# Broadcast of the row-maximum rows by DMA, a split operand copy, and a re-timed issue order within each slot

A Trainium2 kernel in raw Bass, reviewed for correctness before it was run.

## The reference

~~~python
import numpy as np
import jax
import jax.numpy as jnp
def _softmax(x, axis=-1):
    return jax.nn.softmax(x, axis=axis)
def _gelu(x):
    return jax.nn.gelu(x, approximate=True)
def _silu(x):
    return jax.nn.silu(x)
def _sigmoid(x):
    return jax.nn.sigmoid(x)
def _layernorm(x, axis=-1, eps=1e-05):
    m = jnp.mean(x, axis=axis, keepdims=True)
    v = jnp.var(x, axis=axis, keepdims=True)
    return (x - m) / jnp.sqrt(v + eps)
def _scatter_add(tgt, idx, src, axis=0):
    return tgt.at[idx].add(src)
def _segment_sum(src, seg, n):
    return jax.ops.segment_sum(src, seg, n)
kernel_name = 'mk_seq_preln_d1_jaxref_r4_24ad5a'
def setup_inputs(seed: int=0):
    np.random.seed(seed)
    _w = jnp.asarray
    def _L0_attn_setup():
        import jax, jax.numpy as jnp
        import numpy as np
        import math
        DIM = 256
        NUM_HEADS = 16
        HEAD_DIM = DIM // NUM_HEADS
        MAX_BIAS = 8.0
        SCALE = HEAD_DIM ** (-0.5)
        def _alibi_slopes(n):
            def pow2(n):
                start = 2.0 ** (-2.0 ** (-(math.log2(n) - 3)))
                return [start * start ** i for i in range(n)]
            if math.log2(n).is_integer():
                return pow2(n)
            c = 2 ** math.floor(math.log2(n))
            return pow2(c) + _alibi_slopes(2 * c)[0::2][:n - c]
        def _rotate_half(t):
            t1, t2 = jnp.split(t, 2, axis=-1)
            return jnp.concatenate([-t2, t1], axis=-1)
        key = jax.random.key(seed)
        k1, k2, k3, k4 = jax.random.split(key, 4)
        B, N, C = (2, 512, DIM)
        x = jax.random.normal(k1, (B, N, C), dtype=jnp.float32)
        qkv_w = jax.random.normal(k2, (3 * C, C), dtype=jnp.float32) * C ** (-0.5)
        proj_w = jax.random.normal(k3, (C, C), dtype=jnp.float32) * C ** (-0.5)
        proj_b = jax.random.normal(k4, (C,), dtype=jnp.float32) * 0.01
        slopes = jnp.asarray(np.array(_alibi_slopes(NUM_HEADS), dtype=np.float32))
        return {'x': x, 'qkv_w': qkv_w, 'proj_w': proj_w, 'proj_b': proj_b, 'slopes': slopes}
    _L0_attn_in = _L0_attn_setup()
    def _L0_ffn_setup():
        import jax, jax.numpy as jnp
        import numpy as np
        key = jax.random.key(seed)
        k1, k2, k3, k4, k5 = jax.random.split(key, 5)
        d_in, d_out, r = (256, 256, 32)
        x = jax.random.normal(k1, (8, 2048, d_in), dtype=jnp.float32)
        W = jax.random.normal(k2, (d_out, d_in), dtype=jnp.float32) * (1.0 / np.sqrt(d_in))
        b = jax.random.normal(k3, (d_out,), dtype=jnp.float32) * 0.01
        V_r = jax.random.normal(k4, (d_in, r), dtype=jnp.float32) * (1.0 / np.sqrt(d_in))
        C = jax.random.normal(k5, (d_out, r), dtype=jnp.float32) * (1.0 / np.sqrt(r))
        return {'x': x, 'W': W, 'b': b, 'V_r': V_r, 'C': C}
    _L0_ffn_in = _L0_ffn_setup()
    _d = {'L0_attn_x': _L0_attn_in['x'], 'L0_attn_qkv_w': _L0_attn_in['qkv_w'], 'L0_attn_proj_w': _L0_attn_in['proj_w'], 'L0_attn_proj_b': _L0_attn_in['proj_b'], 'L0_attn_slopes': _L0_attn_in['slopes'], 'L0_ffn_W': _L0_ffn_in['W'], 'L0_ffn_b': _L0_ffn_in['b'], 'L0_ffn_V_r': _L0_ffn_in['V_r'], 'L0_ffn_C': _L0_ffn_in['C']}
    _x0 = _d['L0_attn_x']
    _d['L0_attn_x'] = jax.random.normal(jax.random.fold_in(jax.random.key(seed), 1), (32, 512, 256), dtype=_x0.dtype)
    del _x0
    return _d
def reference(L0_attn_x, L0_attn_qkv_w, L0_attn_proj_w, L0_attn_proj_b, L0_attn_slopes, L0_ffn_W, L0_ffn_b, L0_ffn_V_r, L0_ffn_C):
    def _L0_attn_ref(x, qkv_w, proj_w, proj_b, slopes):
        import jax, jax.numpy as jnp
        import numpy as np
        import math
        DIM = 256
        NUM_HEADS = 16
        HEAD_DIM = DIM // NUM_HEADS
        MAX_BIAS = 8.0
        SCALE = HEAD_DIM ** (-0.5)
        def _alibi_slopes(n):
            def pow2(n):
                start = 2.0 ** (-2.0 ** (-(math.log2(n) - 3)))
                return [start * start ** i for i in range(n)]
            if math.log2(n).is_integer():
                return pow2(n)
            c = 2 ** math.floor(math.log2(n))
            return pow2(c) + _alibi_slopes(2 * c)[0::2][:n - c]
        def _rotate_half(t):
            t1, t2 = jnp.split(t, 2, axis=-1)
            return jnp.concatenate([-t2, t1], axis=-1)
        B, N, C = x.shape
        H, D = (NUM_HEADS, HEAD_DIM)
        qkv = (x @ qkv_w.T).reshape(B, N, 3, H, D).transpose(2, 0, 3, 1, 4)
        q, k, v = (qkv[0], qkv[1], qkv[2])
        inv_freq = 1.0 / 10000.0 ** (jnp.arange(0, D, 2, dtype=jnp.float32) / D)
        freqs = jnp.arange(N, dtype=jnp.float32)[:, None] * inv_freq[None, :]
        sin = jnp.tile(jnp.sin(freqs), (1, 2))
        cos = jnp.tile(jnp.cos(freqs), (1, 2))
        q = q * cos + _rotate_half(q) * sin
        k = k * cos + _rotate_half(k) * sin
        attn = jnp.einsum('bhqd,bhkd->bhqk', q, k) * SCALE
        pos = jnp.arange(N, dtype=jnp.float32)
        diff = pos[None, :] - pos[:, None]
        diff = jnp.where(diff > 0, 0.0, diff)
        alibi = diff[None, :, :] * slopes[:, None, None] * MAX_BIAS
        attn = attn + alibi[None]
        w = jax.nn.softmax(attn, axis=-1)
        out = jnp.einsum('bhqk,bhkd->bhqd', w, v)
        out = out.transpose(0, 2, 1, 3).reshape(B, N, C)
        return out @ proj_w.T + proj_b
    def _L0_ffn_ref(x, W, b, V_r, C):
        import jax, jax.numpy as jnp
        import numpy as np
        base = jnp.einsum('bsd,od->bso', x, W) + b
        correction = jnp.einsum('bsr,or->bso', jnp.einsum('bsd,dr->bsr', x, V_r), C)
        return base + correction
    x = L0_attn_x
    x = x + _L0_attn_ref(_layernorm(x, axis=-1), L0_attn_qkv_w, L0_attn_proj_w, L0_attn_proj_b, L0_attn_slopes)
    x = x + _L0_ffn_ref(_layernorm(x, axis=-1), L0_ffn_W, L0_ffn_b, L0_ffn_V_r, L0_ffn_C)
    return x
_drawn_inputs = setup_inputs
def setup_inputs(seed=0):
    import zlib
    import numpy as np
    out = dict(_drawn_inputs(seed))
    spreads = {}
    factors = {'L0_attn_proj_b': 6.307, 'L0_ffn_b': 8.0}
    for name, (base, spread) in spreads.items():
        noise = np.random.default_rng([zlib.crc32(name.encode()), seed]).standard_normal(out[name].shape)
        drawn = base * np.exp(spread * noise) if base else spread * noise
        out[name] = jnp.asarray(drawn.astype(out[name].dtype))
    for name, factor in factors.items():
        out[name] = (out[name] * factor).astype(out[name].dtype)
    return out
~~~

## The kernel before

This version passed the check below.

~~~python
from contextlib import ExitStack
import numpy as np
import concourse.bass as bass
from concourse import mybir
F32 = mybir.dt.float32
BF16 = mybir.dt.bfloat16
ALU = mybir.AluOpType
ACT = mybir.ActivationFunctionType
P = 128
NB, N, C = 32, 512, 256
H, D = 16, 16
T = N // P
KC = C // P
HG = 4
G = H // HG
R_LORA = 32
MAX_BIAS = 8.0
SCALE = float(D) ** -0.5
EPS = 1e-5
LOWEST = -3.0e38
QK_ROWS = 6 * D
M_ROW = QK_ROWS
BIAS_ROW = M_ROW + 2 * HG
U_W = N + (T - 1) * P
S_LOAD, S_STAT, S_NORM = -12, -10, -9
S_XT, S_G0, S_V = -8, -5, -6
S_U0 = -2
S_VCOPY0 = -2
S_MS0, S_E0, S_PV0, S_O0 = 5, 6, 7, 12
S_RES, S_RESB, S_F1, S_F2, S_LN2, S_F3, S_F4 = 20, 22, 25, 29, 31, 32, 33
SHIFT = -S_LOAD
SLOTS = H
T_BANKS = 3
DEPTH = 3
def shape_constants():
    f = np.float32
    inv_freq = (f(1.0) / np.power(f(10000.0), np.arange(0, D, 2, dtype=f) / f(D))).astype(f)
    freqs = (np.arange(N, dtype=f)[:, None] * inv_freq[None, :]).astype(f)
    sin, cos = np.sin(freqs.astype(np.float64)).astype(f), np.cos(freqs.astype(np.float64)).astype(f)
    def tile(a):
        return np.repeat(a.reshape(T, P, 1, -1), HG, axis=2).transpose(1, 0, 2, 3)
    rope_cos = tile(np.concatenate([cos, cos], 1)).reshape(P, -1)
    rope_sin = tile(np.concatenate([-sin, sin], 1)).reshape(P, -1)
    q = np.arange(P, dtype=f)[:, None]
    toep = np.minimum(np.arange(U_W, dtype=f)[None, :] - (U_W - N) - q, 0).astype(f)
    diag = np.minimum(q - np.arange(P, dtype=f)[None, :], 0).astype(f)
    rows = P - M_ROW
    kpat, qpat = np.zeros((rows, N), f), np.zeros((rows, N), f)
    kpick, qpick = np.zeros((rows, 4), f), np.zeros((rows, 4), f)
    tile_of, within = np.arange(N) // P, np.arange(N) % P
    kpat[0:2 * HG] = 1.0
    r = BIAS_ROW - M_ROW
    for j in range(T - 1):
        later, mine = (tile_of > j).astype(f), (tile_of == j).astype(f)
        for part in range(3):
            kpat[r], qpat[r] = mine, -later * (within + 1)
            kpick[r, part], qpick[r, 3] = 1, 1
            r += 1
        for part in range(3):
            kpat[r], qpat[r] = mine * (P - 1 - within), -later
            kpick[r, 3], qpick[r, part] = 1, 1
            r += 1
        if j < T - 2:
            for part in range(3):
                kpat[r], qpat[r] = mine, -later * P * (tile_of - j - 1)
                kpick[r, part], qpick[r, 3] = 1, 1
                r += 1
    assert r == rows
    mrow = np.zeros((rows, H), f)
    for h in range(H):
        mrow[2 * (h % HG):2 * (h % HG) + 2, h] = -1.0
    return {"rope_cos": rope_cos, "rope_sin": rope_sin, "toep": toep, "diag": diag,
            "pat": np.stack([qpat, kpat], 1).reshape(rows, -1), "pick": np.concatenate([qpick, kpick, mrow], 1),
            "ident": np.eye(P, dtype=f)}
class Batch:
    def __init__(self, i, d):
        self.i, self.d = i, d
    def before(self):
        return Batch(self.i, self.d + 1)
    def index(self):
        return self.i - self.d
class Event:
    def __init__(self, sem, per, step=1):
        self.sem, self.per, self.step = sem, per, step
    def mark(self, instruction):
        instruction.then_inc(self.sem, self.step)
    def wait(self, engine, b, k):
        rest = (k - b.d * self.per) * self.step
        if isinstance(b.i, int):
            value = b.i * self.per * self.step + rest
            if value > 0:
                engine.wait_ge(self.sem, value)
        else:
            engine.wait_ge(self.sem, b.i * (self.per * self.step) + rest)
class MiscBanks:
    BANKS = 2
    def __init__(self, full):
        self.full = full
        self.base, self.slope, self.n = 0, 0, 0
        self.first = 0
        self.emptied = []
    def fill(self, pe):
        if len(self.emptied) == self.BANKS:
            ev, b, k = self.emptied[0]
            ev.wait(pe, b, k)
        return (self.first + self.n) % self.BANKS
    def filled(self, matmul, ev, b, k):
        matmul.then_inc(self.full, 1)
        self.n += 1
        self.emptied = self.emptied[-(self.BANKS - 1):] + [(ev, b, k)]
        return self.n
    def wait_full(self, engine, b, unit):
        engine.wait_ge(self.full, b.i * self.slope + (self.base + unit) if self.slope else self.base + unit)
def layer(nc, x, qkv_w, proj_w, proj_b, slopes, w, wb, v_r, c_r, consts, out):
    pe, dve, act, pool, sp = nc.tensor, nc.vector, nc.scalar, nc.gpsimd, nc.sync
    ctx = ExitStack()
    with ctx:
        def sb(name, shape, dt=F32):
            return ctx.enter_context(nc.sbuf_tensor(name, shape, dt))
        def ps(name, shape, dt=F32):
            return ctx.enter_context(nc.psum_tensor(name, shape, dt))
        def sem(name):
            return ctx.enter_context(nc.semaphore(name))
        def event(name, per, step=1):
            return Event(sem(name), per, step)
        ident = sb("ident", [P, P])
        ident_b = sb("ident_b", [P, P], BF16)
        rope_cos = sb("rope_cos", [P, T * HG * D])
        rope_sin = sb("rope_sin", [P, T * HG * D])
        diag = sb("diag", [P, P])
        alibi = sb("alibi", [P, H, U_W])
        slope8 = sb("slope8", [P, H])
        wqkv_t = sb("wqkv_t", [P, KC, 3 * C])
        proj_t = sb("proj_t", [P, KC, C])
        ffn_t = sb("ffn_t", [P, KC, C])
        proj_bias = sb("proj_bias", [P, C])
        ffn_bias = sb("ffn_bias", [P, C])
        minus_half = sb("minus_half", [P, T])
        eps = sb("eps", [P, T])
        ones = sb("ones", [P, 1])
        x_in = sb("x_in", [P, T, C])
        stats = sb("stats", [P, 2, T, 6])
        mean_var = sb("mean_var", [P, 2, T, 2])
        var_eps = sb("var_eps", [P, 2, T])
        rstd = sb("rstd", [P, 2, T])
        x_hat = sb("x_hat", [P, T, C])
        xt = sb("xt", [P, KC, N])
        rope_a = sb("rope_a", [P, 2, T * HG * D])
        rope_b = sb("rope_b", [P, 2, T * HG * D])
        rest1 = sb("rest1", [P, 2, T * HG * D])
        qka = sb("qka", [P, 2, 2, T, HG, 6, D], BF16)
        at = sb("at", [P, H, 2, N], BF16)
        v_stage = sb("v_stage", [P, T, C])
        v_one = sb("v_one", [P, T, H, 32])
        row_max = sb("row_max", [P, 2, T, HG])
        max2 = sb("max2", [P, T, HG, 2], BF16)
        junk = sb("junk", [P, T, N], BF16)
        pt = sb("pt", [P, 2, T, N])
        o_sb = sb("o_sb", [P, HG, P])
        r_den = sb("r_den", [P, HG, T])
        attn = sb("attn", [P, T, C])
        attn_t = sb("attn_t", [P, KC, N])
        x_res = sb("x_res", [P, T, C])
        x1 = sb("x1", [P, T, C])
        x_hat2 = sb("x_hat2", [P, T, C])
        x2t = sb("x2t", [P, KC, N])
        y = sb("y", [P, T, C])
        ps_s = ps("ps_s", [P, 2, N])
        ps_t = ps("ps_t", [P, T_BANKS, N])
        ps_o = ps("ps_o", [P, HG, P])
        ps_misc = ps("ps_misc", [P, MiscBanks.BANKS, 512])
        s_ld = sem("s_ld")
        s_w = sem("s_w")
        wld = pt[:, 0, :, :].rearrange("p a b -> p (a b)")
        wq_nat = wld[:, 0:6 * C].rearrange("p (a c) -> p a c", a=6)
        wld2 = pt[:, 1, :, :].rearrange("p a b -> p (a b)")
        proj_nat = wld2[:, 0:512].rearrange("p (a c) -> p a c", a=2)
        w_nat = wld2[:, 512:1024].rearrange("p (a c) -> p a c", a=2)
        vr_nat = wld2[:, 1024:1088].rearrange("p (a c) -> p a c", a=2)
        cr_nat = wld2[:, 1088:1152].rearrange("p (a c) -> p a c", a=2)
        toep = y[:, :, :].rearrange("p a b -> p (a b)")
        pat = x1[M_ROW:P, :, :].rearrange("p a b -> p (a b)").rearrange("p (s n) -> p s n", s=2)
        pick = x_hat[M_ROW:P, 0, 0:8 + H]
        side = x_hat[M_ROW:P, 1, 0:2 * H].rearrange("p (s h) -> p s h", s=2)
        part = x_hat[M_ROW:P, 2, 0:5 * H].rearrange("p (s h) -> p s h", s=5)
        partb = junk[M_ROW:P, 0, 0:3 * H].rearrange("p (s h) -> p s h", s=3)
        vc_t = x_res[0:R_LORA, 0:2, :].rearrange("p a b -> p (a b)")
        loads = [
            (ident[:, :], consts["ident"]), (rope_cos[:, :], consts["rope_cos"]),
            (rope_sin[:, :], consts["rope_sin"]), (diag[:, :], consts["diag"]),
            (toep[:, 0:U_W], consts["toep"]), (pat, consts["pat"].rearrange("p (s n) -> p s n", s=2)),
            (pick, consts["pick"]),
            (wq_nat, qkv_w.rearrange("(a p) c -> p a c", p=P)),
            (proj_nat, proj_w.rearrange("(a p) c -> p a c", p=P)),
            (w_nat, w.rearrange("(a p) c -> p a c", p=P)),
            (vr_nat, v_r.rearrange("(a p) c -> p a c", p=P)),
            (cr_nat, c_r.rearrange("(a p) c -> p a c", p=P)),
            (slope8[:, :], slopes.partition_broadcast(P)),
            (proj_bias[:, :], proj_b.partition_broadcast(P)),
            (ffn_bias[:, :], wb.partition_broadcast(P)),
        ]
        for dst, src in loads:
            sp.dma_start(dst, src).then_inc(s_ld, 16)
        n_ld = 16 * len(loads)
        step = [0]
        def chain(engine, instruction):
            instruction.then_inc(s_w, 1)
            step[0] += 1
        def after_chain(engine):
            engine.wait_ge(s_w, step[0])
        dve.wait_ge(s_ld, n_ld)
        dve.memset(v_one[:, :, :, :], 1.0)
        dve.memset(ps_o[:, :, :], 0.0)
        dve.memset(minus_half[:, :], -0.5)
        dve.memset(eps[:, :], EPS)
        dve.memset(ones[:, :], 1.0)
        dve.tensor_copy(ident_b[:, :], ident[:, :])
        dve.tensor_scalar(wq_nat[:, 0:2, :], wq_nat[:, 0:2, :], SCALE, None, ALU.mult)
        chain(dve, dve.tensor_scalar(slope8[:, :], slope8[:, :], MAX_BIAS, None, ALU.mult))
        after_chain(dve)
        for h in range(H):
            ins = dve.tensor_scalar(alibi[:, h, :], toep[:, 0:U_W], slope8[:, h:h + 1], None, ALU.mult)
        chain(dve, ins)
        s8 = slope8[M_ROW:P, :]
        chain(dve, dve.tensor_copy(partb[:, 0, :], s8)); after_chain(dve)
        chain(dve, dve.tensor_tensor(part[:, 3, :], s8, partb[:, 0, :], ALU.subtract)); after_chain(dve)
        chain(dve, dve.tensor_copy(partb[:, 1, :], part[:, 3, :])); after_chain(dve)
        chain(dve, dve.tensor_tensor(part[:, 4, :], part[:, 3, :], partb[:, 1, :], ALU.subtract)); after_chain(dve)
        chain(dve, dve.tensor_copy(partb[:, 2, :], part[:, 4, :])); after_chain(dve)
        for s in range(2):
            chain(dve, dve.tensor_scalar(side[:, s, :], partb[:, 0, :], pick[:, 4 * s:4 * s + 1],
                                         pick[:, 4 * s + 3:4 * s + 4], ALU.mult, ALU.add)); after_chain(dve)
            for i in (1, 2):
                chain(dve, dve.scalar_tensor_tensor(out=side[:, s, :], in0=partb[:, i, :],
                                                    scalar=pick[:, 4 * s + i:4 * s + i + 1], in1=side[:, s, :],
                                                    op0=ALU.mult, op1=ALU.add)); after_chain(dve)
        chain(dve, dve.tensor_tensor(side[:, 1, :], side[:, 1, :], pick[:, 8:8 + H], ALU.add)); after_chain(dve)
        for h in range(H):
            for s in range(2):
                ins = dve.tensor_scalar(at[M_ROW:P, h, s, :], pat[:, s, :], side[:, s, h:h + 1], None, ALU.mult)
        chain(dve, ins)
        ps_m0 = ps_misc[:, 0, :]
        after_chain(pe)
        pe.wait_ge(s_ld, n_ld)
        flat_t = ps_t[:, :, :].rearrange("p a n -> p (a n)")
        for kc in range(KC):
            for a in range(6):
                pe.transpose(flat_t[:, (kc * 6 + a) * P:(kc * 6 + a + 1) * P],
                             wq_nat[:, a, kc * P:(kc + 1) * P], ident[:, :])
        for kc in range(KC):
            for a in range(2):
                pe.transpose(ps_s[:, kc, a * P:(a + 1) * P], proj_nat[:, a, kc * P:(kc + 1) * P], ident[:, :])
        for a in range(2):
            pe.transpose(ps_m0[0:R_LORA, a * P:(a + 1) * P], vr_nat[:, a, :], ident[:, :])
        for a in range(2):
            ins = pe.transpose(ps_m0[0:R_LORA, C + a * P:C + (a + 1) * P], cr_nat[:, a, :], ident[:, :])
        chain(pe, ins)
        after_chain(dve)
        for kc in range(KC):
            dve.tensor_copy(wqkv_t[:, kc, :], flat_t[:, kc * 3 * C:(kc + 1) * 3 * C])
            dve.tensor_copy(proj_t[:, kc, :], ps_s[:, kc, 0:C])
        chain(dve, dve.tensor_copy(vc_t, ps_m0[0:R_LORA, :]))
        after_chain(pe)
        for kc in range(KC):
            for a in range(2):
                dst = ps_m0[:, kc * C + a * P:kc * C + (a + 1) * P]
                pe.matmul(dst, vc_t[:, kc * P:(kc + 1) * P], vc_t[:, C + a * P:C + (a + 1) * P],
                          start=True, stop=False)
                ins = pe.matmul(dst, w_nat[:, a, kc * P:(kc + 1) * P], ident[:, :], start=False, stop=True)
        chain(pe, ins)
        after_chain(dve)
        chain(dve, dve.tensor_copy(ffn_t[:, :, :].rearrange("p a b -> p (a b)"), ps_m0[:, :]))
        for engine in (pe, act, pool, sp, dve):
            after_chain(engine)
        e_load = event("e_load", 1, 16)
        e_aggr = event("e_aggr", 1)
        e_bn = event("e_bn", 1)
        e_veps = event("e_veps", 1)
        e_rstd = event("e_rstd", 1)
        e_xhat = event("e_xhat", 1)
        e_xt = event("e_xt", KC)
        e_rope = event("e_rope", G)
        e_qk = event("e_qk", G)
        e_hi = event("e_hi", G)
        e_r1 = event("e_r1", G)
        e_mid = event("e_mid", G)
        e_lo = event("e_lo", G)
        e_rep = event("e_rep", G)
        e_at = event("e_at", H)
        e_vs = event("e_vs", 2)
        e_v1 = event("e_v1", G)
        e_s = event("e_s", H * T)
        e_mx = event("e_mx", H * T)
        e_mhi = event("e_mhi", G)
        e_m2 = event("e_m2", G)
        e_mrow = event("e_mrow", G)
        e_st = event("e_st", H * T)
        e_dg = event("e_dg", H * T)
        e_ex = event("e_ex", H * T)
        e_pv = event("e_pv", H)
        e_o = event("e_o", G)
        e_rden = event("e_rden", G)
        e_att = event("e_att", G)
        e_res = event("e_res", 1, 16)
        e_resb = event("e_resb", 1)
        e_aT = event("e_aT", KC)
        e_x1 = event("e_x1", 2)
        e_bn2 = event("e_bn2", 1)
        e_aggr2 = event("e_aggr2", 1)
        e_veps2 = event("e_veps2", 1)
        e_rstd2 = event("e_rstd2", 1)
        e_xhat2 = event("e_xhat2", 1)
        e_x1b = event("e_x1b", 1)
        e_x2t = event("e_x2t", KC)
        e_y = event("e_y", 2)
        e_out = event("e_out", 1, 16)
        misc = MiscBanks(sem("misc_full"))
        def load_x(b):
            e_xhat.wait(sp, b.before(), 1)
            sp.dma_start(x_in[:, :, :], x[b.index()].rearrange("(t p) c -> p t c", p=P)) \
              .then_inc(e_load.sem, 16)
        def ln_stats(b, src, ln, bn, aggr, veps, rs):
            for t in range(T):
                ins = dve.bn_stats(stats[:, ln, t, :], src[:, t, :])
            bn.mark(ins)
            bn.wait(dve, b, 1)
            dve.nop(nofuse=True)
            for t in range(T):
                ins = dve.bn_aggr(mean_var[:, ln, t, :], stats[:, ln, t, :])
            aggr.mark(ins)
            aggr.wait(pool, b, 1)
            veps.mark(pool.tensor_tensor(var_eps[:, ln, :], mean_var[:, ln, :, 1], eps[:, :], ALU.add))
            veps.wait(pool, b, 1)
            rs.mark(pool.tensor_tensor(rstd[:, ln, :], var_eps[:, ln, :], minus_half[:, :], ALU.pow))
        def stats1(b):
            e_load.wait(dve, b, 1)
            ln_stats(b, x_in, 0, e_bn, e_aggr, e_veps, e_rstd)
        def normalise(b, src, dst, ln, rs, done):
            rs.wait(dve, b, 1)
            for t in range(T):
                ins = dve.tensor_scalar(dst[:, t, :], src[:, t, :], mean_var[:, ln, t, 0:1], rstd[:, ln, t:t + 1],
                                        ALU.subtract, ALU.mult)
            done.mark(ins)
        def transpose_tokens(b, kc, src, dst, ready, ready_n, done):
            bank = ps_misc[:, misc.fill(pe), :]
            ready.wait(pe, b, ready_n)
            for t in range(T):
                ins = pe.transpose(bank[:, t * P:(t + 1) * P], src[:, t, kc * P:(kc + 1) * P], ident[:, :])
            unit = misc.filled(ins, done, b, kc + 1)
            yield
            misc.wait_full(act, b, unit)
            done.mark(act.copy(dst[:, kc, :], bank))
        def project_qk(b, g):
            w0 = HG * D
            bank = ps_misc[:, misc.fill(pe), :]
            if g == 0:
                e_xt.wait(pe, b, KC)
            for t in range(T):
                if t:
                    yield
                for kc in range(KC):
                    wt = wqkv_t[:, kc, 0:2 * C].rearrange("p (s o) -> p s o", s=2)[:, :, g * w0:(g + 1) * w0]
                    dst = bank.rearrange("p (s t o) -> p s t o", s=2, t=T)[:, :, t, :]
                    ins = pe.matmul(dst, xt[:, kc, t * P:(t + 1) * P], wt, start=(kc == 0), stop=(kc == KC - 1))
            unit = misc.filled(ins, e_rope, b, g + 1)
            yield
            misc.wait_full(dve, b, unit)
            prev = (b, g) if g else (b.before(), G)
            e_qk.wait(dve, *prev)
            m2 = bank.rearrange("p (s n) -> p s n", s=2)
            m4 = bank.rearrange("p (s n d) -> p s n d", s=2, d=D)
            b4 = rope_b[:, :, :].rearrange("p s (n d) -> p s n d", d=D)
            s4 = rope_sin[:, :].rearrange("p (o n d) -> p o n d", o=1, d=D)
            cos2 = rope_cos[:, :].rearrange("p (o n) -> p o n", o=1).broadcast_to([P, 2, T * HG * D])
            hd = D // 2
            dve.tensor_tensor(rope_a[:, :, :], m2, cos2, ALU.mult)
            for lo, hi in ((0, hd), (hd, 0)):
                ins = dve.tensor_tensor(b4[:, :, :, lo:lo + hd], m4[:, :, :, hi:hi + hd],
                                        s4[:, :, :, lo:lo + hd].broadcast_to([P, 2, T * HG, hd]), ALU.mult)
            e_rope.mark(ins)
            e_rope.wait(pool, b, g + 1)
            e_qk.mark(pool.tensor_tensor(rope_a[:, :, :], rope_a[:, :, :], rope_b[:, :, :], ALU.add))
        def parts(g):
            return qka[:, g % 2, :, :, :, :, :].rearrange("p s t h e d -> p (s t h) e d")
        a3 = rope_a[:, :, :].rearrange("p s (n d) -> p (s n) d", d=D)
        r3 = rest1[:, :, :].rearrange("p s (n d) -> p (s n) d", d=D)
        def high_parts(b, g):
            q5 = parts(g)
            e_qk.wait(act, b, g + 1)
            e_hi.mark(act.copy(q5[:, :, 0, :], a3))
            e_hi.wait(pool, b, g + 1)
            e_r1.mark(pool.tensor_tensor(r3, a3, q5[:, :, 0, :], ALU.subtract))
        def middle_parts(b, g):
            q5 = parts(g)
            e_r1.wait(act, b, g + 1)
            e_mid.mark(act.copy(q5[:, :, 1, :], r3))
            e_mid.wait(pool, b, g + 1)
            n = T * HG
            pool.tensor_tensor(q5[:, 0:n, 5, :], r3[:, 0:n, :], q5[:, 0:n, 1, :], ALU.subtract)
            e_lo.mark(pool.tensor_tensor(q5[:, n:2 * n, 4, :], r3[:, n:2 * n, :], q5[:, n:2 * n, 1, :],
                                         ALU.subtract))
        def repeat_parts(b, g):
            par, n = g % 2, T * HG
            q5 = qka[:, par, :, :, :, :, :].rearrange("p s t h e d -> p (s t h) e d")
            e_mid.wait(dve, b, g + 1)
            dve.tensor_copy(q5[:, 0:n, 2:5:2, :], q5[:, 0:n, 0:1, :].broadcast_to([P, n, 2, D]))
            dve.tensor_copy(q5[:, n:2 * n, 3:6:2, :], q5[:, n:2 * n, 0:1, :].broadcast_to([P, n, 2, D]))
            dve.tensor_copy(q5[:, 0:n, 3, :], q5[:, 0:n, 1, :])
            e_rep.mark(dve.tensor_copy(q5[:, n:2 * n, 2, :], q5[:, n:2 * n, 1, :]))
        def operands(b, h):
            g, hh = divmod(h, HG)
            bank = ps_misc[:, misc.fill(pe), :]
            if hh == 0:
                e_lo.wait(pe, b, g + 1)
                e_rep.wait(pe, b, g + 1)
            for s in range(2):
                if s:
                    yield
                for t in range(T):
                    ins = pe.transpose(bank.bitcast(BF16)[0:QK_ROWS, s * N + t * P:s * N + (t + 1) * P],
                                       qka[:, g % 2, s, t, hh, :, :].rearrange("p e d -> p (e d)"), ident_b[:, :])
            unit = misc.filled(ins, e_at, b, h + 1)
            yield
            misc.wait_full(act, b, unit)
            e_at.mark(act.copy(at[0:QK_ROWS, h, :, :].rearrange("p s n -> p (s n)"), bank.bitcast(BF16)[0:QK_ROWS, :]))
        def project_v(b, u):
            bank = ps_misc[:, misc.fill(pe), :]
            if u == 0:
                e_xt.wait(pe, b, KC)
            for t in (2 * u, 2 * u + 1):
                for kc in range(KC):
                    if t % 2 or kc:
                        yield
                    ins = pe.matmul(bank[:, (t % 2) * C:(t % 2 + 1) * C], xt[:, kc, t * P:(t + 1) * P],
                                    wqkv_t[:, kc, 2 * C:3 * C], start=(kc == 0), stop=(kc == KC - 1))
            unit = misc.filled(ins, e_vs, b, u + 1)
            yield
            misc.wait_full(act, b, unit)
            e_v1.wait(act, b.before(), G)
            e_vs.mark(act.copy(v_stage[:, 2 * u:2 * u + 2, :].rearrange("p t c -> p (t c)"), bank))
        def place_v(b, g):
            e_vs.wait(pool, b, 2)
            e_pv.wait(pool, b.before(), HG * (g + 1))
            one = ones[:, :].rearrange("p (a b c) -> p a b c", a=1, b=1).broadcast_to([P, T, HG, D])
            e_v1.mark(pool.tensor_tensor(
                v_one[:, :, g * HG:(g + 1) * HG, 0:D],
                v_stage[:, :, g * HG * D:(g + 1) * HG * D].rearrange("p t (h d) -> p t h d", d=D), one, ALU.mult))
        def max_scores(b, h, t):
            if t == 0:
                e_at.wait(pe, b, h + 1)
            k = h * T + t
            e_mx.wait(pe, b, k - 1)
            e_s.mark(pe.matmul(ps_s[:, t % 2, :], at[0:QK_ROWS, h, 0, t * P:(t + 1) * P],
                               at[0:QK_ROWS, h, 1, :], start=True, stop=True))
        def row_maximum(b, h, t):
            k = h * T + t
            g, hh = divmod(h, HG)
            if h % HG == 0 and t == 0:
                e_m2.wait(dve, *((b, g - 1) if g >= 2 else (b.before(), G + g - 1)))
            e_s.wait(dve, b, k + 1)
            dve.nop(nofuse=True)
            off = (T - 1 - t) * P
            e_mx.mark(dve.tensor_tensor_reduce(junk[:, t, :], ps_s[:, t % 2, :], alibi[:, h, off:off + N], 1.0, LOWEST,
                                               ALU.add, ALU.max, row_max[:, g % 2, t, hh:hh + 1]))
        def split_max(b, g):
            e_mx.wait(pool, b, (g + 1) * HG * T)
            e_mrow.wait(pool, *((b, g) if g else (b.before(), G)))
            one = ones[:, :].rearrange("p (a b) -> p a b", a=1).broadcast_to([P, T, HG])
            e_mhi.mark(pool.tensor_tensor(max2[:, :, :, 0], row_max[:, g % 2, :, :], one, ALU.mult))
            e_mhi.wait(pool, b, g + 1)
            e_m2.mark(pool.tensor_tensor(max2[:, :, :, 1], row_max[:, g % 2, :, :], max2[:, :, :, 0],
                                         ALU.subtract))
        def max_rows(b, g):
            bank = ps_misc[:, misc.fill(pe), :]
            e_m2.wait(pe, b, g + 1)
            for t in range(T):
                ins = pe.transpose(bank.bitcast(BF16)[M_ROW:BIAS_ROW, t * P:(t + 1) * P],
                                   max2[:, t, :, :].rearrange("p h e -> p (h e)"), ident_b[:, :])
            unit = misc.filled(ins, e_mrow, b, g + 1)
            yield
            misc.wait_full(act, b, unit)
            src = bank.bitcast(BF16)[M_ROW:BIAS_ROW, 0:N].rearrange("p (o n) -> p o n", o=1).broadcast_to([2 * HG, HG, N])
            e_mrow.mark(act.copy(at[M_ROW:BIAS_ROW, g * HG:(g + 1) * HG, 0, :], src))
        def exp_scores(b, h, j):
            k = T * h + j
            if h % HG == 0 and j == 0:
                e_mrow.wait(pe, b, h // HG + 1)
            last = k - T_BANKS if k >= T_BANKS else max(n for n in range(H * T) if n % T_BANKS == k)
            e_ex.wait(pe, b if k >= T_BANKS else b.before(), last + 1)
            e_st.mark(pe.matmul(ps_t[:, k % T_BANKS, :], at[:, h, 1, j * P:(j + 1) * P], at[:, h, 0, :],
                                start=True, stop=True))
        def diagonal_bias(b, h, j):
            k = T * h + j
            e_st.wait(dve, b, k + 1)
            block = ps_t[:, k % T_BANKS, j * P:(j + 1) * P]
            e_dg.mark(dve.scalar_tensor_tensor(out=block, in0=diag[:, :], scalar=slope8[:, h:h + 1], in1=block,
                                               op0=ALU.mult, op1=ALU.add))
        def exponentials(b, h, j):
            k = T * h + j
            e_dg.wait(act, b, k + 1)
            if j == 0:
                e_pv.wait(act, b, h - 1)
            e_ex.mark(act.activation(pt[:, h % 2, j, :], ps_t[:, k % T_BANKS, :], ACT.Exp))
        def weighted_values(b, h):
            g, hh = divmod(h, HG)
            if hh == 0:
                e_v1.wait(pe, b, g + 1)
                e_o.wait(pe, *((b, g) if g else (b.before(), G)))
            for j in range(T):
                if j:
                    yield
                e_ex.wait(pe, b, T * h + j + 1)
                for t in range(T):
                    ins = pe.matmul(ps_o[32 * t:32 * t + D + 1, hh, :], v_one[:, j, h, 0:D + 1],
                                    pt[:, h % 2, j, t * P:(t + 1) * P], start=(j == 0), stop=(j == T - 1),
                                    skip_group_check=True)
            e_pv.mark(ins)
        def o_out(b, g):
            e_pv.wait(act, b, HG * (g + 1))
            e_att.wait(act, *((b, g) if g else (b.before(), G)))
            e_o.mark(act.copy(o_sb[:, :, :], ps_o[:, :, :]))
        def attention_out(b, g):
            bank = ps_misc[:, misc.fill(pe), :]
            e_o.wait(pe, b, g + 1)
            for hh in range(HG):
                ins = pe.transpose(bank[:, hh * P:(hh + 1) * P], o_sb[:, hh, :], ident[:, :])
            unit = misc.filled(ins, e_att, b, g + 1)
            yield
            misc.wait_full(dve, b, unit)
            o4 = bank.rearrange("p (h t d) -> p h t d", h=HG, t=T)
            e_rden.mark(dve.reciprocal(r_den[:, :, :], o4[:, :, :, D]))
            e_rden.wait(dve, b, g + 1)
            if g == 0:
                e_aT.wait(dve, b.before(), KC)
            dst = attn[:, :, g * HG * D:(g + 1) * HG * D].rearrange("p t (h d) -> p h t d", d=D)
            den = r_den[:, :, :].rearrange("p h (t o) -> p h t o", o=1).broadcast_to([P, HG, T, D])
            e_att.mark(dve.tensor_tensor(dst, o4[:, :, :, 0:D], den, ALU.mult))
        def load_residual(b):
            e_x1.wait(sp, b.before(), 2)
            sp.dma_start(x_res[:, :, :], x[b.index()].rearrange("(t p) c -> p t c", p=P)) \
              .then_inc(e_res.sem, 16)
        def residual_bias(b):
            e_res.wait(pool, b, 1)
            bias = proj_bias[:, :].rearrange("p (o c) -> p o c", o=1).broadcast_to([P, T, C])
            e_resb.mark(pool.tensor_tensor(x_res[:, :, :], x_res[:, :, :], bias, ALU.add))
        def out_projection(b, u):
            bank = ps_misc[:, misc.fill(pe), :]
            if u == 0:
                e_aT.wait(pe, b, KC)
            for t in (2 * u, 2 * u + 1):
                for kc in range(KC):
                    if t % 2 or kc:
                        yield
                    ins = pe.matmul(bank[:, (t % 2) * C:(t % 2 + 1) * C], attn_t[:, kc, t * P:(t + 1) * P],
                                    proj_t[:, kc, :], start=(kc == 0), stop=(kc == KC - 1))
            unit = misc.filled(ins, e_x1, b, u + 1)
            yield
            misc.wait_full(dve, b, unit)
            if u == 0:
                e_resb.wait(dve, b, 1)
            two = slice(2 * u, 2 * u + 2)
            e_x1.mark(dve.tensor_tensor(x1[:, two, :], bank.rearrange("p (t c) -> p t c", t=2),
                                        x_res[:, two, :], ALU.add))
        def stats2(b):
            e_x1.wait(dve, b, 2)
            ln_stats(b, x1, 1, e_bn2, e_aggr2, e_veps2, e_rstd2)
            e_out.wait(pool, b.before(), 1)
            bias = ffn_bias[:, :].rearrange("p (o c) -> p o c", o=1).broadcast_to([P, T, C])
            e_x1b.mark(pool.tensor_tensor(y[:, :, :], x1[:, :, :], bias, ALU.add))
        def second_linear(b, u):
            bank = ps_misc[:, misc.fill(pe), :]
            if u == 0:
                e_x2t.wait(pe, b, KC)
            for t in (2 * u, 2 * u + 1):
                for kc in range(KC):
                    if t % 2 or kc:
                        yield
                    ins = pe.matmul(bank[:, (t % 2) * C:(t % 2 + 1) * C], x2t[:, kc, t * P:(t + 1) * P],
                                    ffn_t[:, kc, :], start=(kc == 0), stop=(kc == KC - 1))
            unit = misc.filled(ins, e_y, b, u + 1)
            yield
            misc.wait_full(dve, b, unit)
            if u == 0:
                e_x1b.wait(dve, b, 1)
            two = slice(2 * u, 2 * u + 2)
            e_y.mark(dve.tensor_tensor(y[:, two, :], bank.rearrange("p (t c) -> p t c", t=2),
                                       y[:, two, :], ALU.add))
        def store(b):
            e_y.wait(sp, b, 2)
            sp.dma_start(out[b.index()].rearrange("(t p) c -> p t c", p=P), y[:, :, :]).then_inc(e_out.sem, 16)
        pieces = []
        def put(slot, places, piece, *args):
            pieces.append((slot + SHIFT, places, piece, args))
        heavy2, heavy4 = (8, 16, 33, 38, 46), (8, 16, 33, 38, 46)
        put(S_LOAD, (0,), load_x)
        put(S_STAT, (48,), stats1)
        put(S_NORM, (80,), lambda b: normalise(b, x_in, x_hat, 0, e_rstd, e_xhat))
        for kc in range(KC):
            put(S_XT + kc, (58, 60), lambda b, kc=kc: transpose_tokens(b, kc, x_hat, xt, e_xhat, 1, e_xt))
        for g in range(G):
            put(S_G0 + HG * g, heavy4, project_qk, g)
            put(S_G0 + HG * g + 1, (24,), high_parts, g)
            put(S_G0 + HG * g + 1, (74,), middle_parts, g)
            put(S_G0 + HG * g + 2, (12,), repeat_parts, g)
            put(S_VCOPY0 + HG * g, (50,), place_v, g)
            put(S_MS0 + HG * g - 1, (98,), split_max, g)
            put(S_MS0 + HG * g, (66, 72), max_rows, g)
            put(S_O0 + HG * g - 1, (24,), o_out, g)
            put(S_O0 + HG * g, (56, 61), attention_out, g)
        for u in range(2):
            put(S_V + 2 * u, heavy2, project_v, u)
            put(S_F2 + u, heavy2, out_projection, u)
            put(S_F4 + u, heavy2, second_linear, u)
        for h in range(H):
            put(S_U0 + h, (84, 86, 95), operands, h)
            put(S_PV0 + h, (30, 48, 64, 82), weighted_values, h)
            for t in range(T):
                put(h, (25 * t,), max_scores, h, t)
                put(h, (25 * t + 1,), row_maximum, h, t)
            for j in range(T):
                put(S_E0 + h, (25 * j + 5,), exp_scores, h, j)
                put(S_E0 + h, (25 * j + 20,), diagonal_bias, h, j)
                put(S_E0 + h, (25 * j + 21,), exponentials, h, j)
        for kc in range(KC):
            put(S_F1 + kc, (66, 72), lambda b, kc=kc: transpose_tokens(b, kc, attn, attn_t, e_att, G, e_aT))
            put(S_F3, (57 + 9 * kc, 62 + 10 * kc),
                lambda b, kc=kc: transpose_tokens(b, kc, x_hat2, x2t, e_xhat2, 1, e_x2t))
        put(S_RES, (0,), load_residual)
        put(S_RESB, (50,), residual_bias)
        put(S_LN2, (2,), stats2)
        put(S_LN2, (90,), lambda b: normalise(b, x1, x_hat2, 1, e_rstd2, e_xhat2))
        put(S_F4 + 1, (52,), store)
        assert max(p[0] for p in pieces) < DEPTH * SLOTS and min(p[0] for p in pieces) >= 0
        def body(i, alive):
            for slot in range(SLOTS):
                now = [p for p in pieces if p[0] % SLOTS == slot and p[0] // SLOTS in alive]
                parts_of = sorted((place, n, k) for n, p in enumerate(now) for k, place in enumerate(p[1]))
                runs = {}
                for _, n, k in parts_of:
                    at_slot, places, piece, args = now[n]
                    if k == 0:
                        runs[n] = piece(Batch(i, at_slot // SLOTS), *args)
                    if runs[n] is not None:
                        done = next(runs[n], "end") == "end"
                        assert done == (k == len(places) - 1), piece
        for i in range(DEPTH):
            body(i, [d for d in range(DEPTH) if 0 <= i - d < NB])
        units = sum(len(p[1]) > 1 for p in pieces if p[2] is not weighted_values)
        before, last = misc.n, misc.emptied
        with nc.Fori(DEPTH, NB) as i:
            misc.slope, misc.base, misc.n = units, before - units * DEPTH, 0
            misc.first = before % MiscBanks.BANKS
            misc.emptied = [(ev, Batch(i, b.d + 1), k) for ev, b, k in last]
            body(i, range(DEPTH))
            assert misc.n == units and units % MiscBanks.BANKS == 0
            assert [(ev, b.d, k) for ev, b, k in misc.emptied] == [(ev, b.d, k) for ev, b, k in last]
        misc.first, misc.slope, misc.base, misc.n = 0, 0, 0, before + units * (NB - DEPTH)
        misc.emptied = [(ev, Batch(NB - 1, b.d), k) for ev, b, k in last]
        for i in range(NB, NB + DEPTH - 1):
            body(i, [d for d in range(DEPTH) if 0 <= i - d < NB])
        e_out.wait(sp, Batch(NB - 1, 0), 1)
_INS = ["L0_attn_x", "L0_attn_qkv_w", "L0_attn_proj_w", "L0_attn_proj_b", "L0_attn_slopes",
        "L0_ffn_W", "L0_ffn_b", "L0_ffn_V_r", "L0_ffn_C"]
def kernel(**inputs):
    import numpy as _np
    import concourse.bacc as _bacc
    from concourse import mybir as _mybir
    from concourse.bass_utils import run_bass_kernel_spmd as _run
    nc = _bacc.Bacc("TRN2", target_bir_lowering=False, num_devices=1)
    arrays, args, consts = {}, [], {}
    for name in _INS:
        a = _np.ascontiguousarray(inputs[name])
        arrays[f"in_{name}_dram"] = a
        args.append(nc.dram_tensor(f"in_{name}_dram", a.shape, _mybir.dt.from_np(a.dtype),
                                   kind="ExternalInput").ap())
    for name, a in shape_constants().items():
        a = _np.ascontiguousarray(a)
        arrays[f"const_{name}_dram"] = a
        consts[name] = nc.dram_tensor(f"const_{name}_dram", a.shape, _mybir.dt.from_np(a.dtype),
                                      kind="ExternalInput").ap()
    out = nc.dram_tensor("out_dram", (NB, N, C), _mybir.dt.float32, kind="ExternalOutput").ap()
    layer(nc, *args, consts, out)
    r = _run(nc, [arrays], core_ids=[0])
    return r.results[0]["out_dram"]
~~~

## The change

The change takes load off the Scalar engine. The row-maximum rows are copied once into a small staging tile `max_t`, and a DMA on the sync queue then broadcasts them to the four heads of the group. The operand copy is cut into two shorter copies, so that the exponentials are not held behind one long evacuation. The places of the transposes and evacuations within a slot are moved to spread the Scalar work evenly between the exponentials.

~~~diff
--- before.py
+++ after.py
@@ -153,8 +153,9 @@
         v_stage = sb("v_stage", [P, T, C])
         v_one = sb("v_one", [P, T, H, 32])
         row_max = sb("row_max", [P, 2, T, HG])
         max2 = sb("max2", [P, T, HG, 2], BF16)
+        max_t = sb("max_t", [P, N], BF16)
         junk = sb("junk", [P, T, N], BF16)
         pt = sb("pt", [P, 2, T, N])
         o_sb = sb("o_sb", [P, HG, P])
         r_den = sb("r_den", [P, HG, T])
@@ -292,9 +293,10 @@
         e_s = event("e_s", H * T)
         e_mx = event("e_mx", H * T)
         e_mhi = event("e_mhi", G)
         e_m2 = event("e_m2", G)
-        e_mrow = event("e_mrow", G)
+        e_mt = event("e_mt", G)
+        e_mrow = event("e_mrow", G, 16)
         e_st = event("e_st", H * T)
         e_dg = event("e_dg", H * T)
         e_ex = event("e_ex", H * T)
         e_pv = event("e_pv", H)
@@ -421,9 +423,13 @@
                                        qka[:, g % 2, s, t, hh, :, :].rearrange("p e d -> p (e d)"), ident_b[:, :])
             unit = misc.filled(ins, e_at, b, h + 1)
             yield
             misc.wait_full(act, b, unit)
-            e_at.mark(act.copy(at[0:QK_ROWS, h, :, :].rearrange("p s n -> p (s n)"), bank.bitcast(BF16)[0:QK_ROWS, :]))
+            for s in range(2):
+                if s:
+                    yield
+                ins = act.copy(at[0:QK_ROWS, h, s, :], bank.bitcast(BF16)[0:QK_ROWS, s * N:(s + 1) * N])
+            e_at.mark(ins)
         def project_v(b, u):
             bank = ps_misc[:, misc.fill(pe), :]
             if u == 0:
                 e_xt.wait(pe, b, KC)
@@ -475,13 +481,19 @@
             e_m2.wait(pe, b, g + 1)
             for t in range(T):
                 ins = pe.transpose(bank.bitcast(BF16)[M_ROW:BIAS_ROW, t * P:(t + 1) * P],
                                    max2[:, t, :, :].rearrange("p h e -> p (h e)"), ident_b[:, :])
-            unit = misc.filled(ins, e_mrow, b, g + 1)
+            unit = misc.filled(ins, e_mt, b, g + 1)
             yield
             misc.wait_full(act, b, unit)
-            src = bank.bitcast(BF16)[M_ROW:BIAS_ROW, 0:N].rearrange("p (o n) -> p o n", o=1).broadcast_to([2 * HG, HG, N])
-            e_mrow.mark(act.copy(at[M_ROW:BIAS_ROW, g * HG:(g + 1) * HG, 0, :], src))
+            if g == 0:
+                e_mrow.wait(act, b.before(), G)
+            else:
+                e_mrow.wait(act, b, g)
+            e_mt.mark(act.copy(max_t[M_ROW:BIAS_ROW, :], bank.bitcast(BF16)[M_ROW:BIAS_ROW, 0:N]))
+            e_mt.wait(sp, b, g + 1)
+            src = max_t[M_ROW:BIAS_ROW, :].rearrange("p (o n) -> p o n", o=1).broadcast_to([2 * HG, HG, N])
+            sp.dma_start(at[M_ROW:BIAS_ROW, g * HG:(g + 1) * HG, 0, :], src).then_inc(e_mrow.sem, 16)
         def exp_scores(b, h, j):
             k = T * h + j
             if h % HG == 0 and j == 0:
                 e_mrow.wait(pe, b, h // HG + 1)
@@ -595,25 +607,25 @@
         put(S_LOAD, (0,), load_x)
         put(S_STAT, (48,), stats1)
         put(S_NORM, (80,), lambda b: normalise(b, x_in, x_hat, 0, e_rstd, e_xhat))
         for kc in range(KC):
-            put(S_XT + kc, (58, 60), lambda b, kc=kc: transpose_tokens(b, kc, x_hat, xt, e_xhat, 1, e_xt))
+            put(S_XT + kc, (80, 98.5), lambda b, kc=kc: transpose_tokens(b, kc, x_hat, xt, e_xhat, 1, e_xt))
         for g in range(G):
             put(S_G0 + HG * g, heavy4, project_qk, g)
             put(S_G0 + HG * g + 1, (24,), high_parts, g)
             put(S_G0 + HG * g + 1, (74,), middle_parts, g)
             put(S_G0 + HG * g + 2, (12,), repeat_parts, g)
             put(S_VCOPY0 + HG * g, (50,), place_v, g)
             put(S_MS0 + HG * g - 1, (98,), split_max, g)
-            put(S_MS0 + HG * g, (66, 72), max_rows, g)
-            put(S_O0 + HG * g - 1, (24,), o_out, g)
-            put(S_O0 + HG * g, (56, 61), attention_out, g)
+            put(S_MS0 + HG * g, (2, 23), max_rows, g)
+            put(S_O0 + HG * g - 2, (98,), o_out, g)
+            put(S_O0 + HG * g, (80, 88), attention_out, g)
         for u in range(2):
             put(S_V + 2 * u, heavy2, project_v, u)
             put(S_F2 + u, heavy2, out_projection, u)
             put(S_F4 + u, heavy2, second_linear, u)
         for h in range(H):
-            put(S_U0 + h, (84, 86, 95), operands, h)
+            put(S_U0 + h, (57, 59, 73, 97), operands, h)
             put(S_PV0 + h, (30, 48, 64, 82), weighted_values, h)
             for t in range(T):
                 put(h, (25 * t,), max_scores, h, t)
                 put(h, (25 * t + 1,), row_maximum, h, t)
@@ -621,10 +633,10 @@
                 put(S_E0 + h, (25 * j + 5,), exp_scores, h, j)
                 put(S_E0 + h, (25 * j + 20,), diagonal_bias, h, j)
                 put(S_E0 + h, (25 * j + 21,), exponentials, h, j)
         for kc in range(KC):
-            put(S_F1 + kc, (66, 72), lambda b, kc=kc: transpose_tokens(b, kc, attn, attn_t, e_att, G, e_aT))
-            put(S_F3, (57 + 9 * kc, 62 + 10 * kc),
+            put(S_F1 + kc, (82, 99), lambda b, kc=kc: transpose_tokens(b, kc, attn, attn_t, e_att, G, e_aT))
+            put(S_F3, (6 + 25 * kc, 22 + 25 * kc),
                 lambda b, kc=kc: transpose_tokens(b, kc, x_hat2, x2t, e_xhat2, 1, e_x2t))
         put(S_RES, (0,), load_residual)
         put(S_RESB, (50,), residual_bias)
         put(S_LN2, (2,), stats2)
~~~

## The check

The check is the build for the chip, then a run in the instruction-level simulator with its race detector on. The run must end, and the outputs must be finite and agree with the reference within bounds. The ways it can end:

A. it passes
B. a data race: two accesses to the same memory (SBUF, PSUM or DRAM) that nothing orders, a PSUM bank conflict among them
C. a semaphore race: a wait that different increments can meet, or an increment or clear that is not ordered with a wait and can change what the wait sees
D. deadlock or hang: instructions wait on each other for ever, whether the build finds the cycle, the simulator stops, or the run times out
E. NaN or inf turns up in an output or on the way
F. wrong values: finite, but they differ from the reference by more than the check allows
G. a read of memory that was never written or still holds another tile's data, or an access out of bounds
H. the build refuses the kernel: no space, an operand or instruction that the hardware rules do not allow, or a check of the builder such as low-precision accumulation
I. the chip stops the program with an error

## The review, before the run

**New buffer and semaphores.**
- `max_t` is written by ACT and read by the sync DMA. The DMA waits on `e_mt.wait(sp, b, g + 1)`. The next ACT write waits on `e_mrow` for the previous group, or for `(b.before(), G)` when g is 0. Closed.
- `e_mrow` has step 16 and one DMA per group, so 64 per batch. `Event.wait` multiplies by the step, and DMAs never overlap on it because ACT waits for the last one. No semaphore race.
- The DMA overwrites `at[M_ROW:BIAS_ROW, ...]`, which the previous batch's `exp_scores` read. ACT waited `e_dg` (after `e_st`) for those heads before marking `e_mt`, so the order carries over.
- `split_max` still waits on `e_mrow`, which now comes later than the transpose that reads `max2`. Safe.

**Split operand copy.** There are four places and three yields, and `e_at` is marked only after the second half. The bank is therefore held until place 97.

**Builder checks.** There are still 40 misc units, which is even. No fill-to-filled interval overlaps another. SBUF grows by 1 KiB to about 197 KiB per partition, under the roughly 208 KiB that the Trainium skill's SBUF page gives as usable. The source broadcast is a legal repeated read.

**o_out.** It moves to place 98 of slot 10+4g, after the last `weighted_values` part at 82 in that slot. `e_att` and `e_o` still guard `o_sb` and `ps_o`.

**The two misc banks against in-order queues.** `fill` makes PE wait for the unit two back. That wait is safe only if the evacuation does not depend on PE work emitted later. Slots below are modulo 16 after `SHIFT`.
- Slot 0: `attention_out` at 80 waits for slot 15's operands. Safe.
- Slot 5: `max_rows` 2, operands 57, x_hat transpose 80, attn transpose 82. The one at 82 waits for this slot's operands, freed at ACT place 97. The last `exp_scores` is at 80, already issued, so this is a stall only.
- Slot 6: the transpose at 82 waits for `project_v`. Safe.
- Slot 12: `attention_out` at 80 waits for the second F3 transpose, freed at 47. Safe.
- Slot 4 is the doubtful one. `S_XT + 0 + 12 = 4`, and `S_O0 + 12 + 12 = 36`, which is 4 mod 16. Both now start at place 80.

**Slot 4 worked out.** The units in PE order are operands of slot 3, operands h=10 (57/59), x_hat transpose kc=0 (80), and `attention_out` g=3 (80). The x_hat transpose waits for slot 3's operands, which is fine. `attention_out` then calls `misc.fill(pe)`, whose `emptied[0]` is `(e_at, b, 11)`, the operands of this same slot.

1. PE stops at place 80 until `e_at` is marked by ACT at place 97.
2. ACT is in order. Before 97 it must run `exponentials(h=2, j=3)` at 25*3+21 = 96, which waits `e_dg` for k+1 = 12.
3. DVE marks that in `diagonal_bias` at place 95, which waits `e_st` 12.
4. `e_st` 12 comes from `exp_scores(h=2, j=3)` on PE, at 25*3+5 = 80.

Ties at place 80 are sorted by `n`, the order of the `put` calls. The transposes are put first, then `attention_out` in the `g` loop, then `exp_scores` in the `h` loop. So `exp_scores` j=3 sits behind the blocked `fill` in the PE queue. The cycle is PE → ACT → DVE → PE. Swapping the two pieces at 80 would not help, since whichever comes second waits on the same operands.

The cycle needs depths 0 (x_hat transpose), 1 (operands and `exp_scores`) and 2 (`attention_out`) alive together. That first happens in `body(2, ...)`, before the `Fori`. Bodies 0 and 1 lack `attention_out` g=3 and get through.

The old places avoided this. Transposes and `attention_out` ran at 56 to 61, and operands filled at 84 and were freed at 95.

Least trusted place: the pair at place 80 in slot 4, together with the `e_at` release moved to 97.

Chances: A 3%, B 2%, C 1%, D 91%, E 0.5%, F 1%, G 0.5%, H 1%, I 0%.

Forecast: D

## The result

The version deadlocked.

~~~text
DeadlockException: Deadlock detected!
simulate(): machine quiescent with 15 timeline(s) still parked — deadlock:
  core 0 I-2397: parked on SemWait { wait: SyncWait { sync_type: semaphore, id: 116, ant_name: Some("e_at"), wait_mode: sem_ge_imm, wait_value: Some(27), wait_reg: None }, receive_overhead_ns: 12 }
  core 0 I-2410: parked on SemWait { wait: SyncWait { sync_type: semaphore, id: 145, ant_name: Some("misc_full"), wait_mode: sem_ge_imm, wait_value: Some(53), wait_reg: None }, receive_overhead_ns: 7 }
  core 0 I-2412: parked on DeviceAcquire { device: Engine { engine: DVE, component: WAIT_STAGE }, role: OTHER, parts: DeviceParts { mask: 65535, mode: 0 } }
  core 0 I-2414: parked on DeviceAcquire { device: Engine { engine: DVE, component: WAIT_STAGE }, role: OTHER, parts: DeviceParts { mask: 65535, mode: 0 } }
  core 0 I-2416: parked on SemWait { wait: SyncWait { sync_type: semaphore, id: 126, ant_name: Some("e_dg"), wait_mode: sem_ge_imm, wait_value: Some(76), wait_reg: None }, receive_overhead_ns: 8 }
  core 0 I-2417: parked on DeviceAcquire { device: Engine { engine: Activation, component: WAIT_STAGE }, role: OTHER, parts: DeviceParts { mask: 65535, mode: 0 } }
  core 0 I-2424: parked on DeviceAcquire { device: Engine { engine: Activation, component: WAIT_STAGE }, role: OTHER, parts: DeviceParts { mask: 65535, mode: 0 } }
  core 0 I-2429: parked on DeviceAcquire { device: Engine { engine: DVE, component: WAIT_STAGE }, role: OTHER, parts: DeviceParts { mask: 65535, mode: 0 } }
  core 0 I-2447: parked on DeviceAcquire { device: Engine { engine: Activation, component: WAIT_STAGE }, role: OTHER, parts: DeviceParts { mask: 65535, mode: 0 } }
  core 0 I-2453: parked on SemWait { wait: SyncWait { sync_type: semaphore, id: 123, ant_name: Some("e_mt"), wait_mode: sem_ge_imm, wait_value: Some(6), wait_reg: None }, receive_overhead_ns: 0 }
  core 0 I-2684: parked on SemWait { wait: SyncWait { sync_type: semaphore, id: 109, ant_name: Some("e_rope"), wait_mode: sem_ge_imm, wait_value: Some(9), wait_reg: None }, receive_overhead_ns: 35 }
  core 0 I-2756: parked on DeviceAcquire { device: Engine { engine: Pool, component: WAIT_STAGE }, role: OTHER, parts: DeviceParts { mask: 65535, mode: 0 } }
  core 0 I-2813: parked on DeviceAcquire { device: Engine { engine: Pool, component: WAIT_STAGE }, role: OTHER, parts: DeviceParts { mask: 65535, mode: 0 } }
  core 0 I-2814: parked on DeviceAcquire { device: Engine { engine: Pool, component: WAIT_STAGE }, role: OTHER, parts: DeviceParts { mask: 65535, mode: 0 } }
[cut]
~~~

## The repair

A later version passed the same check. Against the failing version:

~~~diff
--- before.py
+++ after.py
@@ -22,7 +22,7 @@
 M_ROW = QK_ROWS
 BIAS_ROW = M_ROW + 2 * HG
 U_W = N + (T - 1) * P
-S_LOAD, S_STAT, S_NORM = -12, -10, -9
+S_LOAD, S_STAT, S_NORM = -13, -11, -10
 S_XT, S_G0, S_V = -8, -5, -6
 S_U0 = -2
 S_VCOPY0 = -2
@@ -608,7 +608,7 @@
         put(S_STAT, (48,), stats1)
         put(S_NORM, (80,), lambda b: normalise(b, x_in, x_hat, 0, e_rstd, e_xhat))
         for kc in range(KC):
-            put(S_XT + kc, (80, 98.5), lambda b, kc=kc: transpose_tokens(b, kc, x_hat, xt, e_xhat, 1, e_xt))
+            put(S_XT, (6 + 25 * kc, 22 + 25 * kc), lambda b, kc=kc: transpose_tokens(b, kc, x_hat, xt, e_xhat, 1, e_xt))
         for g in range(G):
             put(S_G0 + HG * g, heavy4, project_qk, g)
             put(S_G0 + HG * g + 1, (24,), high_parts, g)
~~~

## Which parts matter

Each of these was run through the same check:

- only the part of the repair at lines 25 to 25 (from `S_LOAD, S_STAT, S_NORM = -12, -10, -9`) of the failing version: deadlocked, as before
- only the part of the repair at lines 611 to 611 (from `put(S_XT + kc, (80, 98.5), lambda b, kc=kc: transpose_tokens(b, kc, x_`) of the failing version: passed the check

## Why

**The fault.** It lies in the new places of three pieces that share the two misc banks:

- `put(S_XT + kc, (80, 98.5), ...)`
- `put(S_O0 + HG * g, (80, 88), attention_out, g)`
- `put(S_U0 + h, (57, 59, 73, 97), operands, h)`

With `SHIFT` 12, slot 4 holds three misc units: the x_hat transpose kc=0 (4), operands h=10 (20) and `attention_out` g=3 (36). They are alive together for the first time in `body(2, ...)`.

**Emission order in that slot.** Operands fill at 57 and 59. At place 80 come the x_hat transpose, then `attention_out`, then `exp_scores` j=3, because ties follow the order of the `put` calls. `attention_out` waits on DVE at 88, `diagonal_bias` j=3 is at 95, `exponentials` j=3 at 96, and the operands' second copy with `e_at.mark(ins)` at 97.

**The numbers in the message.**

- When `attention_out` calls `misc.fill(pe)`, `emptied[0]` is operands h=10 of batch 1. That is `e_at` 16 + 11 = 27, the first waiter printed.
- Bodies 0 and 1 fill 13 and 30 units. Body 2 fills two in slot 0, two in slot 1, one in slot 2 and two in slot 3, which makes 50. Operands h=10 is 51, the x_hat transpose 52, `attention_out` 53. So `misc_full` 53 is `misc.wait_full(dve, b, unit)` at place 88.
- `exponentials` h=2, j=3 of batch 1 waits for `e_dg` 64 + 12 = 76.

**The cycle.**

1. PE stands at place 80 for `e_at` 27, which ACT marks at 97.
2. ACT stands at 96 for `e_dg` 76, which DVE marks at 95.
3. DVE stands at 88 for `misc_full` 53, which PE would raise from the transposes behind its own wait.

A second path closes as well. `exp_scores` j=3 is queued behind the same PE wait, so `diagonal_bias` could not run even if DVE passed 88.

The `e_mt` 6 waiter (batch 1, g=1, slot 5) and the `e_rope` 9 waiter (batch 2, g=0, slot 7) belong to later slots. They are victims.

**The repair.** The runs of its parts decide. The x_hat line alone passes; the `S_LOAD, S_STAT, S_NORM` line alone still deadlocks.

The line `put(S_XT, (6 + 25 * kc, 22 + 25 * kc), ...)` puts both x_hat units at places 6 and 31 of one slot, freed at 22 and 47. `attention_out` at 80 then finds x_hat kc=1 two units back. Ahead of its release at 47, ACT's pieces in that slot are `exponentials` j=0 and j=1, whose `exp_scores` PE issued at 5 and 30, the copy of x_hat kc=0, and `high_parts` g=3, whose `project_qk` PE issued one slot earlier. None of these waits for PE work behind the `fill` at 80, so this is a cure. Slot 12 already had this shape, with the x_hat2 transposes ahead of `attention_out`.

The other line starts the load, statistics and normalisation one slot earlier. It also raises `SHIFT` to 13, so the x_hat transpose kc=0 and `attention_out` g=3 still meet, now in slot 5. It probably gives the earlier transposes time to find their input; no timing is shown.

**No part in the fault.** `max_t`, `e_mt`, the broadcast DMA and the step of 16 on `e_mrow` do not enter the cycle. The split copy matters only through its release at 97, after the exponentials at 96. Releasing at 95.5 instead should also break the cycle (not run).

**Not settled.** The tool prints no engine for each semaphore waiter and the list is cut. The engines named here come from the code.

## On a chip

Yes, it should hang there too: the waits are ordinary semaphore waits on queues that run in order, and the Trainium skill's page "Debugging Trainium Hangs" names an unsatisfiable set of semaphore waits as a cause of kernel hangs. PE's reordering would not rescue it, since "TensorE: Matmul & The Clock Gate" says only weight loads are pulled ahead while matmuls stay in program order. No run on a chip is shown.

## The review in hindsight

The forecast, the slot, the body and the blocked wait were all right. What decided it was comparing `at_slot` modulo 16 for every unit on the two banks. That showed `S_XT` and `attention_out` g=3 meeting at place 80 of slot 4, with `emptied[0]` released only at place 97.

One step differs from the run. The review says DVE stops because `diagonal_bias` "waits `e_st` 12" and that `exp_scores` j=3 "sits behind the blocked `fill`". The message instead has `misc_full` 53, which counts out to the DVE wait of `attention_out` itself at place 88. DVE stops there and never reaches the `diagonal_bias` at 95.

The review's path is also closed, so the verdict stands. But the tie order at 80 carries less weight than it was given: with `exp_scores` moved ahead of `attention_out`, DVE would still stop at 88 (not run). Listing each engine's waits between places 80 and 97, DVE included, would have shown the cycle that the run met.

## What to carry to other kernels

When issue places move on in-order engines that share a small ring of banks, list for each slot every unit that lands there modulo the slot count, from all pipeline depths. For each fill, find the unit whose release it awaits, and check that everything the releasing engine must do first depends only on work the filling engine has already issued. Include the new unit's own evacuation wait, because it can block a third engine ahead of work the release needs. A collision may show only once all depths are alive, as here in the third body.
